# A change to a kernel

A Trainium2 kernel in raw Bass. Each change is traced through the code before it is run; then its result is given, and at the end why.

## The inputs

From the reference program:

~~~python
kernel_name = 'mk_gps_d1_gnn_r8_9af66a'
~~~

The reference program's inputs, by name, type and shape:

~~~text
x: float32 [12500, 256]
src: int32 [200000]
dst: int32 [200000]
edge_weight: float32 [200000]
L0_gnn_W_l: float32 [256, 256]
L0_gnn_b_l: float32 [256]
L0_gnn_W_r: float32 [256, 256]
L0_mix_Wq: float32 [256, 256]
L0_mix_Wk: float32 [256, 256]
L0_mix_Wv: float32 [256, 256]
L0_mix_Wm: float32 [256, 256]
L0_mix_W1: float32 [512, 512]
L0_mix_W2: float32 [512, 256]
L0_mix_g1: float32 [256]
L0_mix_b1: float32 [256]
L0_mix_g2: float32 [256]
L0_mix_b2: float32 [256]
L0_ffn_attention_mask: float32 [8, 1, 1, 512]
L0_ffn_wr: float32 [256, 1]
L0_ffn_br: float32 [1]
L0_ffn_w1: float32 [256, 1024]
L0_ffn_b1: float32 [1024]
L0_ffn_w2: float32 [1024, 256]
L0_ffn_b2: float32 [256]
~~~

## The kernel

This version passes the check below. Parts that the changes do not touch are left out, as marked.

~~~python
import numpy as np
import concourse.bass as bass
from concourse import mybir
from contextlib import ExitStack
f32 = mybir.dt.float32
f16 = mybir.dt.float16
f32r = mybir.dt.float32r
i32 = mybir.dt.int32
ALU = mybir.AluOpType
ACT = mybir.ActivationFunctionType
AX = mybir.AxisListType
P = 128
N, D, E = 12500, 256, 200000
NBLK = -(-N // P)
NPAD = NBLK * P
LASTROWS = N - (NBLK - 1) * P
NSUP = NBLK // 2
# ... lines 18 to 28 left out
PADNODE = NPAD - 1
# ... lines 30 to 32 left out
LN_EPS, ATT_EPS = 1e-5, 1e-6
HF = 4 * D
KK = max(1, N // 2) - 1
NSEL = -(-KK // P)
LASTSEL = KK - (NSEL - 1) * P
DIGIT = 4
HALFD = 16 // DIGIT
NDIG = 2 * HALFD
CAND = (1 << DIGIT) - 1
PCH = 14
NPCH = NBLK // PCH
CHALF = (NPCH - NPCH // 2, NPCH // 2)
FSTEPS = -(-NSEL // 2)
FSLOTS = 3
BPB = 7
LNS, LNT = 4, 3
# ... lines 49 to 58 stand in the diff
assert NSUP % GCH == 0 and 0 < LASTC < P and KG * 3 == RING and MG == RING and MFULL % 2 == 0
def past(i, k):
    return not isinstance(i, int) or i >= k
def steps(eng, body, n, unroll, tail=0):
    for i in range(min(unroll, n)):
        body(i, i, 0)
    end = (n - tail) // unroll
    if end > 1:
        with eng.Fori(1, end) as j:
            for s in range(unroll):
                body(j * unroll + s, s, j)
    for i in range(max(end, 1) * unroll, n):
        body(i, i % unroll, i // unroll)
def base_rows(i, done):
    n = done
    if i >= GCH + 4 and i % 6 != 5 and GCH * (done // GCH) + GCH + 4 <= i:
        n += 1
    return range(done, n)
def alone(eng, stood):
    eng.sem_inc(stood, 1)
class Chain:
    def __init__(self, eng, sem):
        self.eng, self.sem, self.base, self.n = eng, sem, 0, 0
    def at(self, base):
        self.base, self.n = base, 0
    def link(self, ins):
        self.n += 1
        ins.then_inc(self.sem, 1)
        self.eng.wait_ge(self.sem, self.base + self.n)
def build(nc, x, src, dst, W_l, b_l, W_r, Wq, Wk, Wv, Wm, W1, W2, g1, b1, g2, b2, wr, br, w1, fb1, w2, fb2, out):
    ds = bass.ds
    ctx = ExitStack()
    with ctx:
        def sb(name, shape, dt=f32):
            return ctx.enter_context(nc.sbuf_tensor(name, shape, dt))
        def sem(name):
            return ctx.enter_context(nc.semaphore(name))
        xtab = nc.dram_tensor("xtab", (NPAD, 2 * D), f16, kind="Internal").ap()
# ... lines 97 to 103 stand in the diff
            return t.rearrange("(b p) c -> p b c", p=P)[:, ds(i, n) if not isinstance(i, int) else slice(i, i + n), :]
        def turned(t, i):
            return t[ds(i, 1) if not isinstance(i, int) else slice(i, i + 1), :, :].rearrange("o p c -> p (o c)")
        def flat(v):
            return v.rearrange("p a b -> p (a b)")
        with nc.sbuf_tensor("agg", [P, NBLK, AGW], f32) as agg:
            pass
# ... lines 111 to 117 stand in the diff
        wq_s = sb("wq_s", [P, 2, D])
        wkv_s = sb("wkv_s", [P, 2, 2 * D])
        with nc.sbuf_tensor("lin_raw", [P, 2 * D + LRING * 4 * D], f32r) as lin_raw:
            pass
        wm_s = sb("wm_s", [P, 2, D])
        w1_s = sb("w1_s", [P, 4, 2 * D])
        w2_s = sb("w2_s", [P, 4, D])
        wlT = sb("wlT", [P, 2, D])
        wrT = sb("wrT", [P, 2, D])
        dstF = sb("dstF", [P, NG, TPG])
        srcI = sb("srcI", [P, NG, TPG], i32)
        rstd = sb("rstd", [P, NBLK])
        nmr = sb("nmr", [P, NBLK])
        res_s = sb("res_s", [P, NBLK])
        res_b = sb("res_b", [P, NBLK])
# ... lines 133 to 151 left out
        onehot = sb("onehot", [P, OHN, TPG, P], f16)
# ... lines 153 to 159 left out
        stats = sb("stats", [P, BPB, 6])
        mv = sb("mv", [P, BPB, 2])
        small = sb("small", [P, 64])
        work = sb("work", [P, 7184])
        edges_i = work[:, 0:2 * CH * GE].bitcast(i32).rearrange("p (a c e) -> p a c e", a=2, c=CH)
        edges_f = work[:, 0:2 * CH * GE].rearrange("p (a c e) -> p a c e", a=2, c=CH)
        wlr_n = work[:, 2 * CH * GE:2 * CH * GE + 4 * D].rearrange("p (a n) -> p a n", n=D)
# ... lines 167 to 185 left out
        ffw_in = sem("ffw_in")
# ... lines 187 to 200 left out
        ln_xn = sem("ln_xn")
# ... lines 202 to 204 left out
        ln_hi = sem("ln_hi")
        ln_lo = sem("ln_lo")
        ln_tab = sem("ln_tab")
        res_set = sem("res_set")
        ln_out = [sem(f"ln_out{i}") for i in range(LNT)]
        own_dve = sem("own_dve")
# ... lines 211 to 258 left out
        r_out = [sem(f"r_out{i}") for i in range(2)]
# ... lines 260 to 267 left out
        g_in = [sem(f"g_in{i}") for i in range(GRING)]
# ... lines 269 to 276 left out
        g_base = sem("g_base")
        base_first = sem("base_first")
        base_out = sem("base_out")
# ... lines 280 to 292 left out
        f_wh = sem("f_wh")
# ... lines 294 to 306 left out
        ln_x = [part(allsums, m * BPB * D, (BPB, D)) for m in range(NBATCH)]
        ln_t = [gath_raw[:, s * BPB * D:(s + 1) * BPB * D].bitcast(f16).rearrange("p (b c) -> p b c", c=2 * D)
                for s in range(LNT)]
        ln_ve, ln_rc = (small[:, a:a + BPB] for a in (32, 56))
# ... lines 311 to 313 left out
        kx = [part(work, 512 * s, (2, D)) for s in range(3)]
        kxn = part(work, 1536, (2, D))
        kxT = [part(work, 2048 + 512 * s, (2, SB)) for s in range(3)]
        kmin = part(work, 3584, (2, D))
        kk_s = part(work, 4096, (2, D))
        vaug = part(work, 4608, (2, 2, P + 1))
        qmin = part(work, 5136, (2, SB))
        qout = [part(work, 5648 + 512 * s, (2, SB)) for s in range(3)]
        mx = [part(work, 512 * s, (2, D)) for s in range(2)]
        mxT = [part(work, 1024 + 512 * s, (2, SB)) for s in range(2)]
        mq = [part(work, 2048 + 512 * s, (2, SB)) for s in range(2)]
        mmsgT = part(work, 3072, (2, SB))
        mynT = part(work, 3584, (2, SB))
        mmsg = myn = part(work, 4096, (2, D))
        mh1 = part(work, 4608, (4, SB))
        mr = [part(work, 5632 + 512 * s, (2, D)) for s in range(2)]
        gr = [part(work, 512 * s, (2, D)) for s in range(4)]
        glin = [part(lin_raw, 2 * D + 4 * D * s, (2, 2 * D)) for s in range(LRING)]
        gma = [part(work, 2048 + 512 * s, (2, D)) for s in range(2)]
        gaT = [part(work, 3072 + 512 * s, (2, SB)) for s in range(2)]
# ... lines 334 to 341 left out
        lin_h = [part(flat(wkv_s[:, :, :]), 512 * s, (2, D)).bitcast(f32r) for s in range(2)]
        lin_l = [wq_s[:, :, :], part(work, 6656, (2, D))]
        raw_i = work[0:1, 3584:3584 + 2 * NG].bitcast(i32)
        raw_f = work[0:1, 5648:5648 + 2 * NG].rearrange("o (g k) -> o g k", k=2)
        raw_c, raw_n = (work[0:1, a:a + NG - 1] for a in (6480, 5136))
        pool2 = agg[:, :, :].rearrange("p b c -> p (b c)")
        pool2r = split_raw[:, :, :].rearrange("p b c -> p (b c)")
        topk = dstF[:, :, :].rearrange("p g t -> p (g t)")
        s_tab = part(topk, 0, (HALFD, 16))[:, :, 0:CAND]
        s_unit = part(topk, 64, (HALFD, 16))[:, :, 0:CAND]
        s_cand, s_next, s_counts, s_got = (topk[:, a:a + CAND] for a in (128, 144, 160, 176))
        s_found, s_prefix, s_left, s_above = (topk[:, a:a + 1] for a in (192, 193, 194, 195))
        s_key, s_half = (topk[:, a:a + NBLK].bitcast(i32) for a in (300, 400))
        s_hi, s_low, s_over, s_keys = (topk[:, a:a + NBLK] for a in (500, 600, 700, 800))
        s_rk, s_rcol, s_rpos = (topk[:, a:a + NBLK].bitcast(i32) for a in (900, 1000, 1100))
        s_blk, s_lan = (topk[:, a:a + NSEL] for a in (1200, 1264))
        topk16 = srcI[:, :, :].rearrange("p g t -> p (g t)").bitcast(f16)
        iota16, tri16, ones16 = (topk16[:, a:a + P] for a in (0, 128, 256))
        col16, blk16 = topk16[:, 384:384 + NSEL], topk16[:, 448:448 + NBLK]
        s_eq, s_gt, s_sel, s_ties = (topk16[:, a:a + NBLK] for a in (576, 704, 832, 960))
# ... lines 362 to 370 stand in the diff
        f_xh = [part(pool2r, 5120 + 512 * k, (2, SB)) for k in range(FSLOTS)]
        f_xl = [part(pool2r, 14848 + 512 * k, (2, SB)) for k in range(FSLOTS)]
        fo = [part(pool2, 6656 + 512 * k, (2, D)) for k in range(FSLOTS)]
        fh = part(pool2, 8192, (HF // P, SB))
        f_junk = part(pool2, 10240, (2, D))
        fw1_s = part(pool2, 10752, (2, HF))
        fw2_s = part(pool2, 10752 + 2 * HF, (HF // P, D))
        fh_h = part(pool2r, 16384, (HF // P, SB))
        fw1_h = part(pool2r, 20480, (2, HF))
        fw2_h = part(pool2r, 20480 + 2 * HF, (HF // P, D))
        fh_l = part(pool2r, 8192, (HF // P, SB))
        fw1_l = part(pool2r, 10752, (2, HF))
        fw2_l = part(pool2r, 10752 + 2 * HF, (HF // P, D))
        def seg_values(eng, etype, g0, n):
            table = bnd[0:1, :, :].rearrange("o g k -> o (g k)")
            ap = table[0:1, 3 * g0:3 * g0 + 3 * n] if isinstance(g0, int) else table[0:1, ds(g0 * 3, 3 * n)]
            _, v = nc.values_load_multi_w_load_instructions(
                ap, engines=[etype], min_val=0, max_val=NBLK,
                skip_runtime_bounds_check_because="block numbers of node numbers below NPAD")
# ... lines 390 to 411 left out
                       (g2_s[:, :], g2.unsqueeze(0).to_broadcast([P, D])),
                       (b2_s[:, :], b2.unsqueeze(0).to_broadcast([P, D])),
                       (fb2_s[:, :], fb2.unsqueeze(0).to_broadcast([P, D])),
                       (wr_s[:, :], wr.rearrange("d o -> o d").to_broadcast([P, D])),
                       (br_s[:, :], br.unsqueeze(0).to_broadcast([P, 1])),
                       (g1_s[:, :], g1.rearrange("(c p) -> p c", p=P)),
                       (b1_s[:, :], b1.rearrange("(c p) -> p c", p=P)),
                       (fb1_s[:, :], fb1.rearrange("(c p) -> p c", p=P))]
        def bcast(v, n, w=D):
            return v.unsqueeze(1).to_broadcast([P, n, w])
        block = ctx.enter_context(nc.Block())
        @block.sync
        def _(e):
            def ln_load(m):
                e.dma_start(ln_x[m], rows(x, m * BPB, BPB)).then_inc(ln_x_in[m % LNS], 16)
# ... lines 427 to 432 stand in the diff
                e.dma_start(edges_i[:, a, 0:CH - 1, :],
                            t[0:(CH - 1) * P * GE].rearrange("(c p e) -> p c e", p=P, e=GE)).then_inc(edges_in, 16)
            e.wait_ge(edges_pad, 2)
            o = (CH - 1) * P * GE
            for a, t in ((0, src), (1, dst)):
                e.dma_start(edges_i[0:LASTC, a, CH - 1, :],
                            t[o:FULLG * GE].rearrange("(p e) -> p e", e=GE)).then_inc(edges_in, 16)
                e.dma_start(edges_i[LASTC:LASTC + 1, a, CH - 1, 0:RESTE],
                            t[FULLG * GE:E].rearrange("(p e) -> p e", p=1)).then_inc(edges_in, 16)
            ln_load(2)
            ln_load(3)
            e.dma_start(wlr_n[:, 0:2, :], W_l.rearrange("(c p) n -> p c n", p=P)).then_inc(wlr_in, 16)
            e.dma_start(wlr_n[:, 2:4, :], W_r.rearrange("(c p) n -> p c n", p=P)).then_inc(wlr_in, 16)
            for m in range(NBATCH):
# ... lines 447 to 453 stand in the diff
            e.wait_ge(tr_ps, 2 * CH + 2)
            for i in range(2):
                e.dma_start(kx[i], rows(x, 2 * i)).then_inc(k_x_in[i], 16)
            e.wait_ge(bnd_out, 16)
            e.dma_start(raw_i, bounds_d[0:NG, :].rearrange("(o g) k -> o (g k)", o=1)).then_inc(bnd_in, 16)
            with nc.allow_non_contiguous_dma("a few hundred biases"):
                for to, of in later_loads:
                    e.dma_start(to, of).then_inc(wts_in, 16)
            def k_io(i, s, j):
                if not (isinstance(i, int) and i >= NSUP - 2):
                    if past(i, 1):
                        e.wait_ge(k_xn, i)
                    e.dma_start(kx[(s + 2) % 3], rows(x, 2 * i + 4)).then_inc(k_x_in[(s + 2) % 3], 16)
                e.wait_ge(k_xnT, i + 1)
                e.dma_start(turned(xt_d, i), flat(kxT[s])).then_inc(xt_out[s], 16)
                e.wait_ge(k_Q, i + 1)
                e.dma_start(turned(q_d, i), flat(qout[s])).then_inc(q_out[s], 16)
# ... lines 471 to 475 left out
            def m_load(i, s):
                e.dma_start(mx[s], rows(x, 2 * i)).then_inc(m_x_in[s], 16)
                e.dma_start(flat(mq[s]), turned(q_d, i)).then_inc(m_q_in[s], 16)
            def m_load_xT(i, s):
                e.dma_start(flat(mxT[s]), turned(xt_d, i)).then_inc(m_xT_in[s], 16)
            m_load(0, 0)
            m_load_xT(0, 0)
            def l_store(i, s):
                e.wait_ge(l_lo, i + 1)
                to = turned(lin_d, i)
                e.dma_start(to[:, 0:2 * D], flat(lin_h[s].bitcast(f32))).then_inc(l_out[s], 16)
                e.dma_start(to[:, 2 * D:4 * D], flat(lin_l[s])).then_inc(l_out[s], 16)
            def m_io(i, s, j):
                if not (isinstance(i, int) and i == NSUP - 1):
                    if past(i, 1):
                        e.wait_ge(m_xs, i)
                        e.wait_ge(m_nd_ps, i)
# ... lines 493 to 499 stand in the diff
                    m_load_xT(i + 1, 1 - s)
                if past(i, 2):
# ... lines 502 to 511 stand in the diff
            for k in range(2):
                e.wait_ge(r_out[k], 16 * (GRING // 2))
            for i in range(GRING):
# ... lines 515 to 525 stand in the diff
                        e.wait_ge(r_out[k], 16 * len(range(k, NSUP, 2)))
# ... lines 527 to 540 stand in the diff
            e.dma_start(fw2_s, w2.rearrange("(k p) n -> p k n", p=P)).then_inc(ffw_in, 16)
            e.wait_ge(coef_set, 1)
            e.dma_start(coef_d.rearrange("(p b) k -> p (b k)", p=P), flat(gcoef)).then_inc(coef_out, 16)
            for s in range(FSLOTS):
                e.wait_ge(f_out[s], 32 * len(range(s, FSTEPS - 1, FSLOTS)) + (16 if (FSTEPS - 1) % FSLOTS == s else 0))
        @block.gpsimd
        def _(e):
            e.memset(edges_i[:, 0, CH - 1, :], 0).then_inc(edges_pad, 1)
            e.memset(edges_i[:, 1, CH - 1, :], PADNODE).then_inc(edges_pad, 1)
            e.memset(ones[:, :], 1.0).then_inc(cst, 1)
            e.memset(ident[:, :], 0.0).then_inc(cst, 1)
            e.wait_ge(cst, 2)
            e.affine_select(out=ident[:, :], in_=ident[:, :], compare_op=ALU.not_equal, fill=1.0,
                            base=0, pattern=[[-1, P]], channel_multiplier=1).then_inc(cst, 1)
            e.affine_select(out=tri[:, :], in_=ones[:, :], compare_op=ALU.is_gt, fill=0.0,
                            base=0, pattern=[[1, P]], channel_multiplier=-1).then_inc(cst, 1)
            hm = headm[:, :].rearrange("p (h d) -> p h d", d=DH)
            e.affine_select(out=hm, in_=ones[:, :].rearrange("p (h d) -> p h d", d=DH), compare_op=ALU.is_ge, fill=0.0,
                            base=0, pattern=[[-DH, P // DH], [0, DH]], channel_multiplier=1).then_inc(cst, 1)
            e.wait_ge(cst, 5)
            e.affine_select(out=hm, in_=hm, compare_op=ALU.is_ge, fill=0.0,
                            base=DH - 1, pattern=[[DH, P // DH], [0, DH]], channel_multiplier=-1).then_inc(cst, 1)
            e.affine_select(out=lastvalid[:, :], in_=ones[:, 0:1], compare_op=ALU.is_gt, fill=0.0,
                            base=LASTROWS, pattern=[[0, 1]], channel_multiplier=-1).then_inc(cst, 1)
            e.iota(iotaf[:, :], pattern=[[1, P]], base=0, channel_multiplier=0,
                   allow_small_or_imprecise_dtypes=True).then_inc(cst, 1)
            e.iota(blkbase[:, :], pattern=[[P, NBLK + 1]], base=0, channel_multiplier=0,
                   allow_small_or_imprecise_dtypes=True).then_inc(cst, 1)
            e.iota(pcol[:, :], pattern=[[0, 1]], base=0, channel_multiplier=1,
                   allow_small_or_imprecise_dtypes=True).then_inc(cst, 1)
            e.wait_ge(edges_in, 96)
# ... lines 572 to 578 stand in the diff
            ln_sent(e, NBATCH)
            e.memset(gath[:, :, 2 * D:2 * D + 1], 1.0).then_inc(ones_set, 1)
            for g in range(NG):
                s = g % RING
                if g >= RING:
                    e.wait_ge(grp_used, g - RING + 1)
                    alone(e, stood)
                for t in range(TPG):
                    if g * TPG + t >= NG * TPG - GPAD:
                        continue
                    e.indirect_dma_start(
                        out=gath[:, TPG * s + t, 0:2 * D], out_offset=None, in_=xtab[:, :],
                        in_offset=bass.IndirectOffsetOnAxis(ap=srcI[:, g, t:t + 1], axis=0)
                    ).then_inc(rows_in[s], 16)
            e.wait_ge(l_ps, NSUP)
# ... lines 594 to 596 left out
            for i in range(NSUP):
# ... lines 598 to 600 left out
                e.dma_start(flat(glin[i % LRING]), turned(lin_d, i)).then_inc(lin_in[i % LRING], 16)
            e.wait_ge(s_idx, 1)
            e.wait_ge(base_first, 16 * NFIRST)
            e.wait_ge(base_out, 16 * (NSUP - NFIRST))
# ... lines 605 to 637 left out
        def _(e):
# ... lines 639 to 643 left out
            e.reg_mov(full, 0)
            held, before, since = (e.alloc_register(f"dve_{n}") for n in ("held", "before", "since"))
            e.reg_mov(held, 0)
            e.reg_mov(since, 0)
            v.memset(nought[:, :], 0.0).then_inc(seg_done, OHN)
            def ln_stats(m):
                own.at(3 * m)
                e.wait_ge(ln_x_in[m % LNS], 16 * (m // LNS) + 16)
                for k in range(BPB):
                    last = v.bn_stats(stats[:, k, :], ln_x[m][:, k, :])
                own.link(last)
                alone(e, stood)
                for k in range(BPB):
                    last = v.bn_aggr(mv[:, k, :], stats[:, k, :])
                own.link(last)
# ... lines 659 to 664 stand in the diff
                                       op0=ALU.mult, op1=ALU.mult).then_inc(ln_tab, 1)
            def ln_low(m):
# ... lines 667 to 672 stand in the diff
                v.tensor_copy(dstF[:, c * P:c * P + n, :],
# ... lines 674 to 682 stand in the diff
            v.tensor_reduce(lo_hi[:, :, 1], edges_f[:, 1, :, :], AX.X, ALU.max).then_inc(bnd_found, 1)
            e.wait_ge(bnd_found, 2)
            v.tensor_copy(small_i[:, 0:2 * CH], small[:, 48:48 + 2 * CH]).then_inc(bnd_whole, 1)
            e.wait_ge(bnd_whole, 1)
            v.tensor_scalar(small_i[:, 0:2 * CH], small_i[:, 0:2 * CH], 7, None, ALU.arith_shift_right
                            ).then_inc(bnd_ready, 1)
            for c in range(CH):
                dst_chunk(c)
            e.wait_ge(tr_ps, 2 * CH + 2)
            v.tensor_copy(wlT[:, :, :], bank(0)).then_inc(tr_ev, 1)
            v.tensor_copy(wrT[:, :, :], bank(1)).then_inc(tr_ev, 1)
            e.wait_ge(ln_tab, NBATCH)
            v.tensor_scalar(res_s[:, :], rstd[:, :], 2.0, 1.0, ALU.mult, ALU.add).then_inc(res_set, 1)
            v.tensor_scalar(res_b[:, :], nmr[:, :], 2.0, None, ALU.mult).then_inc(res_set, 1)
            e.wait_ge(bnd_found, 2)
            v.memset(vaug[:, :, :, P:P + 1], 1.0).then_inc(k_ones, 1)
            e.wait_ge(cst, 10)
            e.wait_ge(agg_zero, NBATCH)
# ... lines 701 to 710 left out
            tab.link(v.scalar_tensor_tensor(out=raw_n, in0=hi[:, 0:NG - 1], scalar=1.0, in1=lo[:, 1:NG],
                                            op0=ALU.add, op1=ALU.subtract))
            tab.link(v.tensor_tensor(raw_n, raw_n, raw_c, ALU.mult))
            tab.link(v.tensor_tensor(bnd[:, 1:NG, 1], raw_n, lo[:, 1:NG], ALU.add))
            tab.link(v.scalar_tensor_tensor(out=raw_n, in0=hi[:, 0:NG - 1], scalar=float(NBLK), in1=raw_c,
                                            op0=ALU.subtract, op1=ALU.mult))
# ... lines 717 to 800 left out
            own_m = 3 * NBATCH
            def m_end(i, s, ch):
# ... lines 803 to 808 left out
                v.tensor_tensor(mr[s], h2, mr[s], ALU.add).then_inc(m_r, 1)
# ... lines 810 to 814 left out
            def l_low(i, s):
                e.wait_ge(l_hi, i + 1)
                v.tensor_tensor(lin_l[s].bitcast(f32r), lin_l[s], lin_h[s].bitcast(f32), ALU.subtract).then_inc(l_lo, 1)
# ... lines 818 to 857 left out
            last_two = [(i, own_m + 10 * NSUP - 10 + 5 * k) for k, i in enumerate((NSUP - 2, NSUP - 1))]
            for t, g in enumerate(tail):
# ... lines 860 to 883 left out
            for r in range(HALFD):
                step = float(1 << (16 - DIGIT * (r + 1)))
                v.tensor_scalar(s_tab[:, r, :], iotaf[:, 1:CAND + 1], step, None, ALU.mult)
# ... lines 887 to 890 left out
            v.tensor_scalar(col16, iotaf[:, 0:NSEL], -64.0, None, ALU.add)
            v.tensor_copy(blk16, iotaf[:, 0:NBLK]).then_inc(s_tab_set, 1)
            def g_sum(i):
                x = gx[i]
                e.wait_ge(g_in[i % GRING], 16 * (i // GRING) + 16)
                e.wait_ge(g_ps, i + 1)
                v.scalar_tensor_tensor(out=x, in0=bank(GP[i % GBANKS]), scalar=0.0, in1=gr[i % GRING],
# ... lines 898 to 934 left out
            own.link(v.tensor_scalar(small[:, 0:1], lastvalid[:, :], 1.0, 3.4e38, ALU.subtract, ALU.mult))
# ... lines 936 to 951 left out
            def search(keys, first):
                v.memset(s_prefix, 0.0)
                own.link(v.tensor_copy(s_cand, s_tab[:, 0, :]))
                for r in range(HALFD):
                    n = first + r
                    for h in range(2):
                        o, w = PCH * sum(CHALF[:h]), PCH * CHALF[h]
                        v.tensor_tensor(s_ge[:, o:o + w, :], keys[:, o:o + w].unsqueeze(2).to_broadcast([P, w, CAND]),
                                        bcast(s_cand, w, CAND), ALU.is_ge).then_inc(s_cnt, 1)
                    if r + 1 < HALFD:
                        v.tensor_scalar(s_next, s_tab[:, r + 1, :], s_prefix, None, ALU.add)
                    if n == 0:
                        coefficients()
                    e.wait_ge(s_tot, n + 1)
                    own.link(v.tensor_reduce(s_counts, part(ps[:, BA, :], 0, (PCH, CAND)).rearrange("p b k -> p k b"),
                                             AX.X, ALU.add))
                    own.link(v.tensor_scalar(s_got, s_counts, float(KK), None, ALU.is_ge, ALU.add,
                                             accum_out=s_found))
                    if r + 1 < HALFD:
                        own.link(v.scalar_tensor_tensor(out=s_cand, in0=s_unit[:, r, :], scalar=s_found, in1=s_next,
# ... lines 972 to 978 stand in the diff
            own.link(v.scalar_tensor_tensor(out=s_keys, in0=s_hi, scalar=s_prefix, in1=s_low,
                                            op0=ALU.is_equal, op1=ALU.mult))
            own.link(v.scalar_tensor_tensor(out=s_keys, in0=s_keys, scalar=-1.0, in1=s_over,
                                            op0=ALU.add, op1=ALU.add))
            search(s_keys, HALFD)
            v.tensor_scalar(s_gt, s_keys, s_prefix, None, ALU.is_gt, ALU.add, accum_out=s_above)
            v.tensor_scalar(s_eq, s_keys, s_prefix, None, ALU.is_equal).then_inc(s_cnt, 1)
            def ranked(n):
                e.wait_ge(s_tot, n)
                v.tensor_copy(s_held, ps[0:NBLK, BB, 0:P]).then_inc(s_cnt, 1)
                e.wait_ge(s_tot, n + 1)
            ranked(NDIG + 1)
            own.link(v.tensor_scalar(s_left, ps[:, BA, 0:1], -1.0, float(KK), ALU.mult, ALU.add))
            own.link(v.scalar_tensor_tensor(out=s_ties, in0=ps[:, BC, 0:NBLK], scalar=s_left, in1=s_eq,
                                            op0=ALU.is_lt, op1=ALU.mult))
            v.tensor_tensor(s_sel, s_ties, s_gt, ALU.add).then_inc(s_cnt, 1)
            ranked(NDIG + 3)
            own.link(v.scalar_tensor_tensor(out=s_rk, in0=s_sel, scalar=-8192.0, in1=ps[:, BC, 0:NBLK],
                                            op0=ALU.mult, op1=ALU.add))
            v.tensor_scalar(s_rcol, s_rk, 7, None, ALU.arith_shift_right)
# ... lines 999 to 1005 stand in the diff
                    e.wait_ge(s_mm, c - 1)
                v.tensor_tensor(s_is[k], bcast(col16, PCH, NSEL), s_col[:, b].unsqueeze(2).to_broadcast([P, PCH, NSEL]),
                                ALU.is_equal).then_inc(s_in_col, 1)
                v.tensor_tensor(s_oh[k], bcast(iota16, PCH, P), s_pos[:, b].unsqueeze(2).to_broadcast([P, PCH, P]),
                                ALU.is_equal)
                e.wait_ge(s_in_col, c + 1)
# ... lines 1012 to 1017 stand in the diff
            v.tensor_tensor(sel_idx[:, :, 1], s_lan, ps[:, BD, NSEL:2 * NSEL], ALU.add).then_inc(s_idx, 1)
            e.wait_ge(f_wh, 2)
            v.tensor_tensor(fw1_l, fw1_s, fw1_h.bitcast(f32), ALU.subtract).then_inc(f_wl, 1)
            v.tensor_tensor(fw2_l, fw2_s, fw2_h.bitcast(f32), ALU.subtract).then_inc(f_wl, 1)
            def f_low_x(i, s):
                e.wait_ge(f_xT_h, i + 1)
                if past(i, FSLOTS):
                    e.wait_ge(f_h_ps, 4 * (i - FSLOTS + 1))
                v.tensor_tensor(f_xl[s], bank(BA), f_xh[s].bitcast(f32), ALU.subtract).then_inc(f_xT, 1)
            def f_norm(i, s, j):
                n = 1 if isinstance(i, int) and i == FSTEPS - 1 else 2
                e.wait_ge(f_in[s], 64 * j + 32 * n)
                for u in range(n):
                    last = v.tensor_scalar(frow[s][:, u, 0:D], frow[s][:, u, D:2 * D], fco[s][:, u, 0:1], fco[s][:, u, 1:2],
                                           ALU.subtract, ALU.mult)
# ... lines 1033 to 1035 left out
            def f_body(i, s, j):
# ... lines 1037 to 1039 left out
                for h in range(4):
                    e.wait_ge(f_hh, 4 * i + h + 1)
                    c = slice(2 * h, 2 * h + 2)
                    v.tensor_tensor(fh_l[:, c, :], fh[:, c, :], fh_h[:, c, :].bitcast(f32), ALU.subtract).then_inc(f_h, 1)
# ... lines 1044 to 1047 left out
                e.wait_ge(f_y_ps, i + 1)
                v.tensor_tensor(f_junk[:, 0:n, :], bank(BF)[:, 0:n, :], bcast(fb2_s[:, :], n), ALU.add).then_inc(f_yb, 1)
                e.wait_ge(f_yb, i + 1)
                if past(i, FSLOTS):
                    e.wait_ge(f_out[s], 32 * j)
                for u in range(n):
                    last = v.scalar_tensor_tensor(out=fo[s][:, u, :], in0=f_junk[:, u, :], scalar=fco[s][:, u, 2:3],
                                                  in1=frow[s][:, u, D:2 * D], op0=ALU.mult, op1=ALU.add)
                last.then_inc(f_o, 1)
            steps(e, f_body, FSTEPS, FSLOTS, 2)
        @block.scalar
        def _(e):
            a = nc.scalar
            own = Chain(e, own_act)
            def src_chunk(c):
                n = min(P, NG - c * P)
# ... lines 1064 to 1085 stand in the diff
            def xn_of(to, of, i, done):
                for u in range(2):
                    k = 2 * i + u
                    c = slice(k, k + 1) if isinstance(k, int) else ds(k, 1)
                    last = a.activation(to[:, u, :], of[:, u, :], ACT.Identity, bias=nmr[:, c], scale=rstd[:, c])
                last.then_inc(done, 1)
            e.wait_ge(ln_tab, NBATCH)
            e.wait_ge(k_x_in[0], 16)
            xn_of(kxn, kx[0], 0, k_xn)
            e.wait_ge(k_xT_ps, 1)
            a.activation(kxT[0], bank(BA), ACT.Copy).then_inc(k_xnT, 1)
            def k_body(i, s, j):
                more = not (isinstance(i, int) and i == NSUP - 1)
                s1 = (s + 1) % 3
                if more:
# ... lines 1101 to 1108 left out
                for u in range(2):
                    last = a.activation(vaug[:, u, :, 0:P], bank(BD)[:, u, :].rearrange("p (c n) -> p c n", c=2),
                                        ACT.Copy)
                if not more:
                    for c in range(2):
                        last = a.activation(vaug[:, 1, c, P:P + 1], lastvalid[:, :], ACT.Copy)
                last.then_inc(k_v, 1)
                if more:
# ... lines 1117 to 1120 left out
                    a.activation(kxT[s1], bank(BA), ACT.Copy).then_inc(k_xnT, 1)
# ... lines 1122 to 1130 left out
            def m_normed(to, of, k, base, done):
                own.at(base)
                own.link(a.activation(ln_f2[k], ln_c2[k], ACT.Sqrt))
                for u in range(2):
                    last = a.activation(ln_b2[k][:, u:u + 1], ln_ng[k][:, u:u + 1], ACT.Copy,
# ... lines 1136 to 1141 left out
            def l_high(i, s):
                e.wait_ge(l_ev, i + 1)
                a.activation(lin_h[s], lin_l[s], ACT.Copy).then_inc(l_hi, 1)
# ... lines 1145 to 1147 left out
            def m_body(i, s, j):
# ... lines 1149 to 1153 left out
                a.activation(mmsgT, bank(BB), ACT.Copy).then_inc(m_msgT, 1)
# ... lines 1155 to 1162 left out
                if past(i, 2):
                    e.wait_ge(r_out[s], 16 * j)
                for u in range(2):
                    k = 2 * i + u
                    c = slice(k, k + 1) if isinstance(k, int) else ds(k, 1)
                    last = a.activation(mr[s][:, u, :], mx[s][:, u, :], ACT.Identity, bias=res_b[:, c], scale=res_s[:, c])
# ... lines 1169 to 1174 left out
            a.activation(ident_r, ident[:, :], ACT.Copy).then_inc(g_id, 1)
            l_high(NSUP - 1, (NSUP - 1) % 2)
            m_norm2(NSUP - 1, 4 * NSUP - 2)
            def g_means(i, s):
                for u in range(2):
                    c = ds(2 * i + u, 1) if not isinstance(i, int) else slice(2 * i + u, 2 * i + u + 1)
                    last = a.activation(gma[s][:, u, :], agg[:, c, 0:D], ACT.Copy, scale=rcnt[:, c])
                last.then_inc(g_ma, 1)
            def g_turned(i, s):
# ... lines 1184 to 1186 left out
                a.activation(gaT[s], bank(G_T[s]), ACT.Copy).then_inc(g_aT, 1)
# ... lines 1188 to 1200 left out
            g_turned(0, 0)
            g_means(2, 0)
            g_turned(1, 1)
            made = 0
            for i in range(NSUP):
                if i + 2 < NSUP:
                    g_turned(i + 2, i % 2)
                if i + 3 < NSUP:
                    e.wait_ge(g_T_ps, i + 2)
                    g_means(i + 3, 1 - i % 2)
                if i % GCH == 1 and i > GCH:
                    g_root(i // GCH - 1)
                for p in base_rows(i, made):
                    g_out(p)
                    made += 1
# ... lines 1216 to 1229 stand in the diff
                    e.wait_ge(f_h_ps, 4 * (i - FSLOTS + 1))
                a.activation(f_xh[s], bank(BA), ACT.Copy).then_inc(f_xT_h, 1)
            f_copy(0, 0)
            def f_high(i, h):
                e.wait_ge(f_g, 4 * i + h + 1)
                a.activation(fh_h[:, 2 * h:2 * h + 2, :], fh[:, 2 * h:2 * h + 2, :], ACT.Copy).then_inc(f_hh, 1)
            def f_body(i, s, j):
                for h in range(4):
                    e.wait_ge(f_h_ps, 4 * i + h + 1)
                    if past(i, 1):
                        e.wait_ge(f_y_ps, i)
                    for c in (2 * h, 2 * h + 1):
                        last = a.activation(fh[:, c, :], bank(BB + h)[:, c % 2, :], ACT.Gelu_apprx_tanh,
                                            bias=fb1_s[:, c:c + 1])
                    last.then_inc(f_g, 1)
# ... lines 1245 to 1249 left out
        def _(e):
# ... lines 1251 to 1303 left out
            e.wait_ge(agg_zero, NBATCH)
# ... lines 1305 to 1417 left out
            for k, g in enumerate(tail):
# ... lines 1419 to 1431 left out
            def g_linear(i):
# ... lines 1433 to 1436 left out
                for k in range(2):
                    t.matmul(flat(to), ident_r, glin[i % LRING][:, k, :], start=k == 0, stop=False, skip_group_check=True)
# ... lines 1439 to 1454 left out
            for r in range(NDIG):
                for c in range(NPCH):
                    if c in (0, CHALF[0]):
                        e.wait_ge(s_cnt, 2 * r + 1 + (c > 0))
                    last = t.matmul(ps[:, BA, 0:PCH * CAND], ones16, flat(s_ge[:, c * PCH:(c + 1) * PCH, :]),
# ... lines 1460 to 1471 left out
            for c in range(NPCH):
                e.wait_ge(s_a, c + 1)
                e.wait_ge(s_lane, c + 1)
                for k in range(PCH):
                    last = t.matmul(ps[:, BD, 0:2 * NSEL], s_oh[c % 2][:, k, :], s_pc[c % 2][:, k, :],
                                    start=c == 0 and k == 0, stop=c == NPCH - 1 and k == PCH - 1, skip_group_check=True)
                last.then_inc(s_mm, 1)
            e.wait_ge(ffw_in, 32)
# ... lines 1480 to 1489 left out
            def split_products(to, left, right, start, stop):
                for k, (l, r) in enumerate(((0, 0), (0, 1), (1, 0))):
# ... lines 1492 to 1494 left out
            def f_body(i, s, j):
# ... lines 1496 to 1498 left out
                for o_ in range(HF // P):
                    if past(i, 1) and o_ % 2 == 0:
                        e.wait_ge(f_g, 4 * i - 3 + o_ // 2)
                    for c in range(2):
                        cols = slice(o_ * P, (o_ + 1) * P)
                        last = split_products(bank(BB + o_ // 2)[:, o_ % 2, :],
                                              [w[:, c, cols] for w in (fw1_h, fw1_l)],
# ... lines 1506 to 1513 left out
                for u in range(n):
                    for c in range(HF // P):
                        if u == 0 and c % 2 == 0:
                            e.wait_ge(f_h, 4 * i + c // 2 + 1)
                        last = split_products(bank(BF)[:, u, :], [h_[:, c, u * P:(u + 1) * P] for h_ in (fh_h, fh_l)],
                                              [w[:, c, :] for w in (fw2_h, fw2_l)], c == 0, c == HF // P - 1)
# ... lines 1520 to 1526 left out
def kernel(**inputs):
# ... lines 1528 to 1531 left out
    for name, key in _INS.items():
        a = np.ascontiguousarray(inputs[key])
        if name == "x":
            padded = np.zeros((NPAD, D), a.dtype)
# ... lines 1536 to 1538 left out
        args[name] = nc.dram_tensor(f"{name}_in", a.shape, mybir.dt.from_np(a.dtype), kind="ExternalInput").ap()
    args["out"] = nc.dram_tensor("out_rows", (NPAD, D), f32, kind="ExternalOutput").ap()
# ... lines 1541 to 1543 left out
~~~

## The check

Each version is built for the chip and then run in the instruction-level simulator with its race detector on. The run must end, and the outputs must be finite and agree with the reference within bounds. A version can fail by a data race, a semaphore race, a deadlock, NaN or inf, wrong values, a read of memory that it has not written, or a refusal by the build. The simulator fills memory that was never written with NaN and refuses most reads of bytes that still belong to an earlier tile.

## Change 1, to the kernel above

~~~diff
--- before.py
+++ after.py
@@ -49,10 +49,11 @@
 OHN = 4
 GPAD = (NG * GE - E) // P
 NBATCH = NBLK // BPB
+LASTCUT = ((0, 4), (4, BPB))
 GROW = 2 * D + 4
 GRING, GBANKS, LRING = 4, 4, 3
 GCH = 7
-NFIRST = 3
+NFIRST = 30
 GCOEF = 4
 AGW = D + 1
 assert NBLK % 2 == 0 and NSEL % 2 == 1 and NBLK % BPB == 0 and NBLK % PCH == 0 and NG * GE >= E and NG <= CH * P
@@ -97,7 +98,7 @@
         bounds_d = nc.dram_tensor("bounds_d", (CH * P, 2), i32, kind="Internal").ap()
         q_d = nc.dram_tensor("q_d", (NSUP, P, 2 * SB), f32, kind="Internal").ap()
         xt_d = nc.dram_tensor("xt_d", (NSUP, P, 2 * SB), f32, kind="Internal").ap()
-        r_d = nc.dram_tensor("r_d", (NPAD, D), f32, kind="Internal").ap()
+        r_d = nc.dram_tensor("r_d", (NSUP, P, 2 * D), f32, kind="Internal").ap()
         lin_d = nc.dram_tensor("lin_d", (NSUP, P, 4 * D), f32, kind="Internal").ap()
         coef_d = nc.dram_tensor("coef_d", (NPAD, GCOEF), f32, kind="Internal").ap()
         def rows(t, i, n=2):
@@ -111,7 +112,8 @@
         def ln_sent(eng, n):
             for k in range(LNT):
                 if len(range(k, n, LNT)):
-                    eng.wait_ge(ln_out[k], 16 * len(range(k, n, LNT)))
+                    twice = n == NBATCH and (n - 1) % LNT == k
+                    eng.wait_ge(ln_out[k], 16 * len(range(k, n, LNT)) + (16 * (len(LASTCUT) - 1) if twice else 0))
         split_raw = sb("split_raw", [P, NBLK, AGW], f32r)
         gath_raw = sb("gath_raw", [P, RING * TPG * GROW // 2])
         gath = gath_raw[:, :].bitcast(f16).rearrange("p (s c) -> p s c", c=GROW)
@@ -362,9 +364,9 @@
         s_col, s_pos = (topk16[:, a:a + NBLK] for a in (1088, 1216))
         s_held = topk16[0:NBLK, 1344:1344 + P]
         sel_idx = pool2[:, 1168:1168 + 2 * NSEL].bitcast(i32).rearrange("p (c k) -> p c k", k=2)
-        s_ge = pool2[:, 0:NBLK * CAND // 2].bitcast(f16).rearrange("p (b k) -> p b k", k=CAND)
-        s_oh, s_is, s_pc = ([pool2[:, a + w * k:a + w * k + PCH * m // 2].bitcast(f16).rearrange("p (b m) -> p b m", b=PCH)
-                             for k in range(2)] for a, w, m in ((15360, 1024, P), (17408, 512, NSEL), (18432, 1024, 2 * NSEL)))
+        s_ge = work[:, 6144:6144 + NBLK * CAND // 2].bitcast(f16).rearrange("p (b k) -> p b k", k=CAND)
+        s_oh, s_is, s_pc = ([work[:, a + w * k:a + w * k + PCH * m // 2].bitcast(f16).rearrange("p (b m) -> p b m", b=PCH)
+                             for k in range(2)] for a, w, m in ((0, 1024, P), (2048, 512, NSEL), (3072, 1024, 2 * NSEL)))
         fstg = [pool2[:, 1760 + 4 * k:1764 + 4 * k].bitcast(i32).rearrange("p (c k) -> p c k", k=2) for k in range(FSLOTS)]
         fco = [pool2[:, 1800 + 8 * k:1808 + 8 * k].rearrange("p (c k) -> p c k", k=GCOEF) for k in range(FSLOTS)]
         frow = [part(pool2, 2048 + 1024 * k, (2, 2 * D)) for k in range(FSLOTS)]
@@ -427,6 +429,10 @@
             def ln_store(m):
                 e.wait_ge(ln_lo, m + 1)
                 e.dma_start(rows(xtab, m * BPB, BPB), ln_t[m % LNT]).then_inc(ln_out[m % LNT], 16)
+            def ln_store_last(m):
+                for h, (a, z) in enumerate(LASTCUT):
+                    e.wait_ge(ln_lo, m + 1 + h)
+                    e.dma_start(rows(xtab, m * BPB + a, z - a), ln_t[m % LNT][:, a:z, :]).then_inc(ln_out[m % LNT], 16)
             ln_load(0)
             ln_load(1)
             for a, t in ((0, src), (1, dst)):
@@ -447,7 +453,9 @@
                 if m + LNS < NBATCH:
                     e.wait_ge(ln_ve_set, m + 1)
                     ln_load(m + LNS)
-                ln_store(m)
+                if m >= 1:
+                    ln_store(m - 1)
+            ln_store_last(NBATCH - 1)
             e.wait_ge(bnd_ready, 1)
             e.dma_start(bounds_d.rearrange("(c p) k -> p c k", p=P),
                         small_i[:, 0:2 * CH].rearrange("p (c k) -> p c k", k=2)).then_inc(bnd_out, 16)
@@ -493,7 +501,7 @@
                     m_load(i + 1, 1 - s)
                 if past(i, 2):
                     e.wait_ge(m_r, i - 1)
-                    e.dma_start(rows(r_d, 2 * i - 4), mr[s]).then_inc(r_out[s], 16)
+                    e.dma_start(turned(r_d, i - 2), flat(mr[s])).then_inc(r_out[s], 16)
                 if not (isinstance(i, int) and i == NSUP - 1):
                     if past(i, 1):
                         e.wait_ge(l_ps, i)
@@ -502,10 +510,10 @@
                     l_store(i - 2, s)
             steps(e, m_io, NSUP, 2)
             e.wait_ge(m_r, NSUP - 1)
-            e.dma_start(rows(r_d, 2 * NSUP - 4), mr[(NSUP - 2) % 2]).then_inc(r_out[(NSUP - 2) % 2], 16)
+            e.dma_start(turned(r_d, NSUP - 2), flat(mr[(NSUP - 2) % 2])).then_inc(r_out[(NSUP - 2) % 2], 16)
             def g_load(i):
                 s = i % GRING
-                e.dma_start(gr[s], rows(r_d, 2 * i)).then_inc(g_in[s], 16)
+                e.dma_start(flat(gr[s]), turned(r_d, i)).then_inc(g_in[s], 16)
             l_store(NSUP - 2, (NSUP - 2) % 2)
             e.wait_ge(l_ps, NSUP)
             e.wait_ge(m_xs, NSUP)
@@ -515,11 +523,10 @@
                 g_load(i)
             l_store(NSUP - 1, (NSUP - 1) % 2)
             e.wait_ge(m_r, NSUP)
-            e.dma_start(rows(r_d, 2 * NSUP - 2), mr[(NSUP - 1) % 2]).then_inc(r_out[(NSUP - 1) % 2], 16)
+            e.dma_start(turned(r_d, NSUP - 1), flat(mr[(NSUP - 1) % 2])).then_inc(r_out[(NSUP - 1) % 2], 16)
             def g_store(p):
                 e.wait_ge(g_base, p + 1)
                 e.dma_start(rows(out, 2 * p), gx[p]).then_inc(base_first if p < NFIRST else base_out, 16)
-            stored, made = 0, 0
             for i in range(NSUP):
                 if i + GRING == NSUP - 4:
                     for k in range(2):
@@ -527,14 +534,9 @@
                 if i + GRING < NSUP:
                     e.wait_ge(g_s, i + 1)
                     g_load(i + GRING)
-                for p in range(stored, made):
-                    g_store(p)
-                stored = made
-                made += len(base_rows(i, made))
-            for p in range(stored, NSUP):
+            for p in range(NSUP):
                 g_store(p)
             e.wait_ge(base_first, 16 * NFIRST)
-            e.wait_ge(base_out, 16 * (NSUP - NFIRST))
             e.wait_ge(g_ma, NSUP)
             e.wait_ge(g_T_ps, NSUP)
             e.dma_start(fw1_s, w1.rearrange("(k p) n -> p k n", p=P)).then_inc(ffw_in, 16)
@@ -572,7 +574,7 @@
             for a in range(2):
                 e.tensor_copy(edges_f[:, a, :, :], edges_i[:, a, :, :]).then_inc(edges_cast, 1)
             for m in range(NBATCH):
-                e.wait_ge(ln_lo, m + 1)
+                e.wait_ge(ln_lo, m + 1 if m < NBATCH - 1 else m + len(LASTCUT))
                 end = (m + 1) * BPB * D if m < NBATCH - 1 else NBLK * AGW
                 e.memset(allsums[:, m * BPB * D:end], 0.0).then_inc(agg_zero, 1)
             e.wait_ge(src_ev, CH)
@@ -659,6 +661,7 @@
                 own.link(v.tensor_scalar(ln_ve, mv[:, :, 1], LN_EPS, None, ALU.add))
                 e.sem_inc(ln_ve_set, 1)
                 v.reciprocal(ln_rc, ln_ve).then_inc(ln_var, 1)
+            def ln_shift(m):
                 e.wait_ge(ln_rstd, m + 1)
                 c = slice(m * BPB, (m + 1) * BPB)
                 v.scalar_tensor_tensor(out=nmr[:, c], in0=mv[:, :, 0], scalar=-1.0, in1=rstd[:, c],
@@ -667,6 +670,11 @@
                 e.wait_ge(ln_hi, m + 1)
                 t = ln_t[m % LNT]
                 v.tensor_tensor(t[:, :, D:2 * D], ln_x[m], t[:, :, 0:D], ALU.subtract).then_inc(ln_lo, 1)
+            def ln_low_last(m):
+                t = ln_t[m % LNT]
+                for h, (a, z) in enumerate(LASTCUT):
+                    e.wait_ge(ln_hi, m + 1 + h)
+                    v.tensor_tensor(t[:, a:z, D:2 * D], ln_x[m][:, a:z, :], t[:, a:z, 0:D], ALU.subtract).then_inc(ln_lo, 1)
             def dst_chunk(c):
                 n = min(P, NG - c * P)
                 e.wait_ge(tr_ps, CH + c + 1)
@@ -674,9 +682,11 @@
                               bank((CH + c) % 8, (TPG, P)).rearrange("p t g -> p g t")[:, 0:n, :]).then_inc(tr_ev, 1)
             for m in range(NBATCH):
                 ln_stats(m)
-                if m > 0:
-                    ln_low(m - 1)
-            ln_low(NBATCH - 1)
+                if m > 1:
+                    ln_low(m - 2)
+                ln_shift(m)
+            ln_low(NBATCH - 2)
+            ln_low_last(NBATCH - 1)
             lo_hi = small[:, 48:48 + 2 * CH].rearrange("p (c k) -> p c k", k=2)
             e.wait_ge(edges_cast, 2)
             v.tensor_reduce(lo_hi[:, :, 0], edges_f[:, 1, :, :], AX.X, ALU.min).then_inc(bnd_found, 1)
@@ -972,7 +982,6 @@
                                                         op0=ALU.mult, op1=ALU.add))
                     own.link(v.scalar_tensor_tensor(out=s_prefix, in0=s_unit[:, r, 0:1], scalar=s_found, in1=s_prefix,
                                                     op0=ALU.mult, op1=ALU.add))
-            e.wait_ge(base_first, 16 * NFIRST)
             search(s_hi, 0)
             v.tensor_scalar(s_over, s_hi, s_prefix, 65536.0, ALU.is_gt, ALU.mult)
             own.link(v.tensor_scalar(s_low, s_low, 1.0, None, ALU.add))
@@ -999,7 +1008,6 @@
             own.link(v.tensor_scalar(s_rpos, s_rk, P - 1, None, ALU.bitwise_and))
             v.tensor_copy(s_col, s_rcol)
             own.link(v.tensor_copy(s_pos, s_rpos))
-            e.wait_ge(base_out, 16 * (NSUP - NFIRST))
             for c in range(NPCH):
                 k, b = c % 2, slice(c * PCH, (c + 1) * PCH)
                 if c >= 2:
@@ -1012,6 +1020,8 @@
                 v.tensor_tensor(s_pc[k][:, :, NSEL:2 * NSEL], s_is[k], blk16[:, b].unsqueeze(2).to_broadcast([P, PCH, NSEL]),
                                 ALU.mult).then_inc(s_a, 1)
             e.wait_ge(s_mm, NPCH)
+            e.wait_ge(base_first, 16 * NFIRST)
+            e.wait_ge(base_out, 16 * (NSUP - NFIRST))
             own.link(v.tensor_scalar(s_blk, ps[:, BD, NSEL:2 * NSEL], float(P), None, ALU.mult))
             v.tensor_scalar(s_lan, ps[:, BD, 0:NSEL], float(NBLK), None, ALU.mult)
             own.link(v.tensor_tensor(sel_idx[:, :, 0], s_blk, ps[:, BD, 0:NSEL], ALU.add))
@@ -1064,22 +1074,33 @@
                 e.wait_ge(tr_ps, c + 1)
                 a.activation(srcI[:, c * P:c * P + n, :],
                              bank(c % 8, (TPG, P)).rearrange("p t g -> p g t")[:, 0:n, :], ACT.Copy).then_inc(src_ev, 1)
-            def ln_norm(m):
+            def ln_root(m):
                 e.wait_ge(ln_var, m + 1)
                 a.activation(rstd[:, m * BPB:m * BPB + BPB], ln_rc, ACT.Sqrt).then_inc(ln_rstd, 1)
-                e.wait_ge(ln_tab, m + 1)
-                for k in range(BPB):
+            def ln_norm(m, p, z):
+                for k in range(p, z):
                     c = slice(m * BPB + k, m * BPB + k + 1)
                     last = a.activation(ln_x[m][:, k, :], ln_x[m][:, k, :], ACT.Identity, bias=nmr[:, c], scale=rstd[:, c])
                 last.then_inc(ln_xn, 1)
-                e.wait_ge(ln_xn, m + 1)
+            def ln_high(m, p, z, n):
+                e.wait_ge(ln_xn, n)
+                a.activation(ln_t[m % LNT][:, p:z, 0:D], ln_x[m][:, p:z, :], ACT.Copy).then_inc(ln_hi, 1)
+            ln_root(0)
+            for m in range(NBATCH - 1):
+                e.wait_ge(ln_tab, m + 1)
+                ln_norm(m, 0, BPB)
+                ln_root(m + 1)
                 if m >= LNT:
                     e.wait_ge(ln_out[m % LNT], 16 * (m // LNT))
-                a.activation(ln_t[m % LNT][:, :, 0:D], ln_x[m], ACT.Copy).then_inc(ln_hi, 1)
-            for m in range(NBATCH):
-                ln_norm(m)
+                ln_high(m, 0, BPB, m + 1)
                 if 3 <= m < 3 + CH:
                     src_chunk(m - 3)
+            m = NBATCH - 1
+            e.wait_ge(ln_tab, m + 1)
+            e.wait_ge(ln_out[m % LNT], 16 * (m // LNT))
+            for h, (p, z) in enumerate(LASTCUT):
+                ln_norm(m, p, z)
+                ln_high(m, p, z, m + 1 + h)
             for to, of in key_loads:
                 e.dma_start(to, of).then_inc(wts_k, 16)
             e.wait_ge(tr_ps, 2 * CH + 2)
@@ -1216,14 +1237,15 @@
             g_root(NSUP // GCH - 1)
             for p in range(made, NSUP):
                 g_out(p)
-            e.wait_ge(ffw_in, 32)
-            a.activation(fw1_h, fw1_s, ACT.Copy).then_inc(f_wh, 1)
-            a.activation(fw2_h, fw2_s, ACT.Copy).then_inc(f_wh, 1)
             for c in range(NPCH):
                 e.wait_ge(s_in_col, c + 1)
                 if c >= 2:
                     e.wait_ge(s_mm, c - 1)
                 a.activation(s_pc[c % 2][:, :, 0:NSEL], s_is[c % 2], ACT.Copy, scale=pcol[:, 0:1]).then_inc(s_lane, 1)
+            e.wait_ge(ffw_in, 32)
+            e.wait_ge(base_out, 16 * (NSUP - NFIRST))
+            a.activation(fw1_h, fw1_s, ACT.Copy).then_inc(f_wh, 1)
+            a.activation(fw2_h, fw2_s, ACT.Copy).then_inc(f_wh, 1)
             def f_copy(i, s):
                 e.wait_ge(f_T_ps, i + 1)
                 if past(i, FSLOTS):
~~~

### Trace

1. Diff hunks in order:
- Constants: adds LASTCUT; NFIRST goes 3 to 30.
- r_d becomes (NSUP, P, 512).
- ln_sent expects one extra 16 on the last slot.
- s_ge, s_oh, s_is and s_pc move from pool2 to work.
- Sync: adds ln_store_last, and the xtab stores lag by one batch.
- r_d stores and loads go through `turned`.
- g_store leaves the load loop, and sync drops its base_out wait.
- gpsimd: the agg_zero wait for the last batch becomes ln_lo 15.
- Vector: ln_shift is split off, ln_low lags by two, ln_low_last is added.
- Vector: the base waits move to just before s_blk.
- Scalar: the LN loop is pipelined. The weight copies follow the s_pc loop and gain a base_out wait.

2. Numbers: NBLK=98, NSUP=49, NBATCH=14, LNT=3, LNS=4. KK=6249, so NSEL=49.

3. Can the LN pipeline lock?
- Scalar order: root(0); then norm(m), root(m+1), high(m).
- Vector order: stats(m), low(m-2), shift(m).
- m=0: stats(0) gives ln_var 1, root(0) gives ln_rstd 1, shift(0) gives ln_tab 1, norm(0) runs.
- root(1) needs ln_var 2, which stats(1) gives with no wait on ACT. shift(1) then needs ln_rstd 2, given.
- m=2: low(0) needs ln_hi 1. Scalar's high(0) follows root(1), whose inputs exist.
- m=8: low(6) needs high(6), which needs ln_out[0] at 32, stores 0 and 3. Both are issued in sync trips up to 4.
- Sync trip q waits ln_ve_set q+1, loads q+4, then store(q-1) waits ln_lo q. That is low(q-1), after stats(q+1), whose load is already out.
- No cycle. The last trip root(13) needs ln_var 14; stats(13) precedes low(11), so it is met.

4. The single-buffered statistics: does the later shift meet overwritten data? `ln_shift(m)` still precedes `ln_stats(m+1)` in Vector's program. The Vector queue is strict FIFO. The next `bn_aggr` stands behind a wait on the last `bn_stats`, issued after the shift, so mv is read first. For ln_rc, shift(m) has waited ln_rstd m+1, so the Sqrt has read it before the next reciprocal. The RAW on mv is covered by the link after `bn_aggr`. own.at(3*m) still matches three links per batch.

5. Last batch, m=13.
- ACT waits ln_out[1] >= 64, which is stores 1, 4, 7 and 10.
- norm(0..4) gives ln_xn 14, high gives ln_hi 14; the second part gives 15 and 15.
- low_last waits ln_hi 14, 15 and gives ln_lo 14, 15. The store waits 14, 15 and covers blocks 91..94 and 95..97.
- ln_out[1] ends at 5*16+16 = 96. ln_sent computes 80+16, because 13 % 3 = 1. Both halves are in flight on one semaphore, but the only later printed wait is the full 96. The Trainium skill's DMA page makes intermediate counts ambiguous and full totals sound.
- gpsimd's final memset waits 13+2=15, so no reader of ln_x[13] remains. Its trip 12 waits 13, as before.

6. Does a shorter scalar loop (m to 12) lose a src_chunk? They run at m=3..2+CH. lo_hi takes small[48:48+2*CH] and ln_rc starts at 56, which suggests CH=4. Trips 3..6 hold them.

7. r_d layout. Store: `turned(r_d, i - 2)` is [P,512] beside flat(mr[s]) [P,512]; load: the same shape for index i. The tail stores use NSUP-2 and NSUP-1. Every printed use was converted, and the same register-index form serves l_store. Loads of recent rows: before g_load(45) sync waits r_out in full (25 and 24 stores). Earlier rows are covered by ACT's `r_out[s], 16*j`, seen through m_r.

8. Sync's g loop without stores: g_load(i+4) waits g_s i+1. Could g_s need a store? Printed g_sum waits g_in and g_ps only; gx[p] is indexed per super-block with no printed reuse. ACT's g_out gives g_base without a printed base wait. Stores then run 0..48. base_first reaches 480, base_out 304, and all waits name those totals.

9. Sync loads fw1_s and fw2_s, pool2 10752..14848, after base_first alone. The gx definition is left out. At a stride of 512 words, gx[28] ends at 14848; at 514, gx[28] ends at 14906. Thirty stores cover either. The g_ma wait remains for agg readers.

10. fw1_h and fw2_h occupy words 20480..24576 of split_raw, which appears to share agg's place. gx 40..47 lie there. ACT now has `e.wait_ge(base_out, 16 * (NSUP - NFIRST))` before both copies. This closes the overwrite that sync's removed wait had closed.

11. Moved scratch in work (7184 words):
- s_ge 6144..6879.
- s_oh 0..896 and 1024..1920.
- s_is 2048..2391 and 2560..2903.
- s_pc 3072..3758 and 4096..4782.
No two overlap, and s_ge fits.

12. Earlier users of those words:
- gr (0..2048): every load is waited by g_in and read by Vector itself, and `own.link` waits follow that read.
- gma and gaT: read by PE; Vector waited g_ps 49, and PE matmuls complete in order. ACT's s_pc write follows s_in_col, hence the same point.
- mr[1], 6144..6656: its DMA reads end before g_load(45), whose g_in Vector waits.
- lin_l[1], 6656..7168: its stores feed lin_d and glin. The l_out wait lines are left out, but the chain needs them for lin_d itself.
- Work names on lines 334 to 341 are left out and cannot be checked.

13. sel_idx at pool2 1168..1266 is still gx[2] territory. Vector now waits base_first and base_out immediately before s_blk, ahead of the sel_idx write. gpsimd keeps both waits before its gathers into pool2.

14. Deadlock at the end? ACT's s_pc loop needs s_in_col, which no longer waits for stores. PE needs s_a and s_lane, then ffw_in 32. Sync gives ffw_in after g_base 49, given before that ACT loop. Vector's f_wh 2 wait follows s_idx; ACT needs only ffw_in and base_out. No cycle. s_lane written before the weight copies frees PE earlier.

15. Weighing. The riskiest new access is ACT's fw1_h write over late gx blocks, closed by the added base_out wait; the next is s_ge at 6144, closed through r_out, g_in and g_ps for every printed neighbour. Counts and orders close everywhere printed. The remaining risk is a hidden work user beside s_ge or s_pc. The forecast is a pass.

Verdict before the run: it passes the check (chance of passing: 86 in 100).

### Result

The version passed the check. It also gave the right result on a Trainium2 chip.

## Why change 1 passed

A near version failed with a data race:

~~~text
RaceCondition: Single-core race (core 0)
WRITE(agg) without proper synchronization with prior op READ(agg) that updates base_first to 48, but this WRITE only waited on base_first >= 0. The prior op is SDMA packets on HWDGE queue of SP (qSPDynamicHW) engines 0,1,2,3,4,5,6,7,8,9,10,11,12,13,14,15 (#543 on engine 0).
Prior Instruction I-462 :  SP DMACopy wait:S[g_base]>=3 out=[dt.float32@out_rows_set+131072:[[256, 128], [32768, 2], [1, 256]]] in=[dt.float32@agg_set+1028:[[25186, 128], [257, 2], [1, 256]]] queue=qSPDynamicHW mode=Copy oob_is_err=True cce_op=AluOpType.bypass single_packet=False ant_dge_precooked=True  update:S[base_first]+=16
[cut]
~~~

From that version to this one:

~~~diff
--- before.py
+++ after.py
@@ -1021,4 +1021,6 @@
                                 ALU.mult).then_inc(s_a, 1)
             e.wait_ge(s_mm, NPCH)
+            e.wait_ge(base_first, 16 * NFIRST)
+            e.wait_ge(base_out, 16 * (NSUP - NFIRST))
             own.link(v.tensor_scalar(s_blk, ps[:, BD, NSEL:2 * NSEL], float(P), None, ALU.mult))
             v.tensor_scalar(s_lan, ps[:, BD, 0:NSEL], float(NBLK), None, ALU.mult)
~~~

The easiest place to break is Vector's write of `sel_idx`, placed at `pool2[:, 1168:1168 + 2 * NSEL]`, words 1168 to 1266 of `agg`. The change removes Vector's earlier `base_first` and `base_out` waits. It can do so because `s_ge`, `s_oh`, `s_is` and `s_pc` now lie in `work`, but `sel_idx` stays in `pool2`.

The near version lacks exactly the two waits now placed after `e.wait_ge(s_mm, NPCH)`. Its message names the read by I-462, the store that waits `g_base` >= 3, so p = 2. It starts at element 1028 with steps [257, 2], [1, 256], covering words 1028 to 1284 and 1285 to 1541. `sel_idx` lies in the first run. The message says the write waited only on `base_first` >= 0. It does not print the writing instruction; likely it is one of the two `sel_idx` writes.

In this version Vector waits `base_first` 480 and `base_out` 304, the full totals of 30 and 19 stores, before `s_blk` and so before `sel_idx`. Full totals matter: the Trainium skill's DMA page says that intermediate semaphore values do not show which bytes have landed.

ACT's `base_out` wait before the `fw1_h` and `fw2_h` copies guards the late blocks in the same way. No run of a version without that wait is shown.

The trace in hindsight. Step 13 decided it: it placed `sel_idx` in "gx[2] territory" and named both waits before `s_blk`, the pair the near version lacks.

Step 10 is false in "gx 40..47 lie there". At the printed stride of 514, `gx[39]` ends at 20559, past 20480, so the range is 39 to 47; the `base_out` wait still covers stores 30 to 48. Step 9 is false in "gx[28] ends at 14906": the last word read gives the end 14392 + 513 = 14905. Thirty stores still cover it.

The message settles the stride of step 9. Step 6's CH = 4 is a guess. Steps 8, 9 and 12 lean on left-out lines (`gx`, the `l_out` waits, other `work` names). The clean run shows no race or hang there.

To carry over. When scratch moves out of a buffer that DMA stores still read and the waits on those stores move later, list every remaining write into that buffer (here among them `sel_idx`, the `fw1_s` and `fw2_s` loads and the `fw1_h` and `fw2_h` copies) and check that, by its engine's own waits or through a chain of waits, the full totals of the stores that read the overwritten words are waited for first.
